# Deeper look-ahead and reordered stages in the first two phases of the fast GNN path, with the shared pipeline helper generalised for the longer lead

A Trainium2 kernel in raw Bass, reviewed for correctness before it was run.

## The reference

~~~python
import numpy as np
import jax
import jax.numpy as jnp
def _softmax(x, axis=-1):
    return jax.nn.softmax(x, axis=axis)
def _gelu(x):
    return jax.nn.gelu(x, approximate=True)
def _silu(x):
    return jax.nn.silu(x)
def _sigmoid(x):
    return jax.nn.sigmoid(x)
def _layernorm(x, axis=-1, eps=1e-05):
    m = jnp.mean(x, axis=axis, keepdims=True)
    v = jnp.var(x, axis=axis, keepdims=True)
    return (x - m) / jnp.sqrt(v + eps)
def _scatter_add(tgt, idx, src, axis=0):
    return tgt.at[idx].add(src)
def _segment_sum(src, seg, n):
    return jax.ops.segment_sum(src, seg, n)
kernel_name = 'mk_gnn_resnorm_d2_gnn_r64_f6167a'
def setup_inputs(seed: int=0):
    np.random.seed(seed)
    _w = jnp.asarray
    def _rec_inputs():
        import jax
        import jax.numpy as jnp
        _gk = jax.random.key(seed)
        x = -0.000202 + 1 * jax.random.normal(jax.random.fold_in(_gk, 1), (50000, 128), jnp.float32)
        _s = jax.random.randint(jax.random.fold_in(_gk, 2), (6250,), 0, 50000, jnp.int32)
        _d = jax.random.randint(jax.random.fold_in(_gk, 3), (6250,), 0, 50000, jnp.int32)
        _loop = jnp.arange(50000, dtype=jnp.int32)
        src = jnp.concatenate([_s, _d, _loop])
        dst = jnp.concatenate([_d, _s, _loop])
        _o = jnp.argsort(dst, stable=True)
        src = src[_o]
        dst = dst[_o]
        return (x, src, dst)
    x, src, dst = _rec_inputs()
    def _L0_gnn_setup():
        import jax, jax.numpy as jnp
        import numpy as np
        N_NODES = 50000
        N_EDGES = 9375
        D = 128
        def _graphconv(h, src_idx, dst_idx, W, b, n_nodes):
            ones = jnp.ones_like(src_idx, dtype=h.dtype)
            deg_out = jax.ops.segment_sum(ones, src_idx, num_segments=n_nodes)
            deg_in = jax.ops.segment_sum(ones, dst_idx, num_segments=n_nodes)
            norm_src = jax.lax.rsqrt(jnp.maximum(deg_out, 1.0))
            norm_dst = jax.lax.rsqrt(jnp.maximum(deg_in, 1.0))
            hs = h * norm_src[:, None]
            msgs = hs[src_idx]
            agg = jax.ops.segment_sum(msgs, dst_idx, num_segments=n_nodes)
            return agg * norm_dst[:, None] @ W + b
        key = jax.random.key(seed)
        ks = jax.random.split(key, 6)
        x = jax.random.normal(ks[0], (N_NODES, D), dtype=jnp.float32)
        src_idx = jax.random.randint(ks[1], (N_EDGES,), 0, N_NODES, dtype=jnp.int64)
        dst_idx = jax.random.randint(ks[2], (N_EDGES,), 0, N_NODES, dtype=jnp.int64)
        W1 = jax.random.normal(ks[3], (D, D), dtype=jnp.float32) * (1.0 / np.sqrt(D))
        b1 = jnp.zeros((D,), dtype=jnp.float32)
        W2 = jax.random.normal(ks[4], (D, D), dtype=jnp.float32) * (1.0 / np.sqrt(D))
        b2 = jnp.zeros((D,), dtype=jnp.float32)
        return {'x': x, 'src_idx': src_idx, 'dst_idx': dst_idx, 'W1': W1, 'b1': b1, 'W2': W2, 'b2': b2}
    _L0_gnn_all = _L0_gnn_setup()
    _L0_gnn_in = {k: v for k, v in _L0_gnn_all.items() if k in ('W1', 'b1', 'W2', 'b2')}
    del _L0_gnn_all
    def _L1_gnn_setup():
        import jax, jax.numpy as jnp
        import numpy as np
        N_NODES = 50000
        N_EDGES = 12500
        D = 128
        def _mlp(h, W1, b1, W2, b2):
            return jax.nn.relu(h @ W1 + b1) @ W2 + b2
        key = jax.random.key(seed)
        ks = jax.random.split(key, 6)
        s = 0.05
        x = jax.random.normal(ks[0], (N_NODES, D), dtype=jnp.float32)
        edge_index = jax.random.randint(ks[1], (2, N_EDGES), 0, N_NODES, dtype=jnp.int64)
        We1 = jax.random.normal(ks[2], (2 * D, D), dtype=jnp.float32) * s
        be1 = jnp.zeros((D,), dtype=jnp.float32)
        We2 = jax.random.normal(ks[3], (D, D), dtype=jnp.float32) * s
        be2 = jnp.zeros((D,), dtype=jnp.float32)
        Wn1 = jax.random.normal(ks[4], (2 * D, D), dtype=jnp.float32) * s
        bn1 = jnp.zeros((D,), dtype=jnp.float32)
        Wn2 = jax.random.normal(ks[5], (D, D), dtype=jnp.float32) * s
        bn2 = jnp.zeros((D,), dtype=jnp.float32)
        return {'x': x, 'edge_index': edge_index, 'We1': We1, 'be1': be1, 'We2': We2, 'be2': be2, 'Wn1': Wn1, 'bn1': bn1, 'Wn2': Wn2, 'bn2': bn2}
    _L1_gnn_all = _L1_gnn_setup()
    _L1_gnn_in = {k: v for k, v in _L1_gnn_all.items() if k in ('We1', 'be1', 'We2', 'be2', 'Wn1', 'bn1', 'Wn2', 'bn2')}
    del _L1_gnn_all
    return {'x': x, 'src': src, 'dst': dst, 'L0_gnn_W1': _L0_gnn_in['W1'], 'L0_gnn_b1': _L0_gnn_in['b1'], 'L0_gnn_W2': _L0_gnn_in['W2'], 'L0_gnn_b2': _L0_gnn_in['b2'], 'L1_gnn_We1': _L1_gnn_in['We1'], 'L1_gnn_be1': _L1_gnn_in['be1'], 'L1_gnn_We2': _L1_gnn_in['We2'], 'L1_gnn_be2': _L1_gnn_in['be2'], 'L1_gnn_Wn1': _L1_gnn_in['Wn1'], 'L1_gnn_bn1': _L1_gnn_in['bn1'], 'L1_gnn_Wn2': _L1_gnn_in['Wn2'], 'L1_gnn_bn2': _L1_gnn_in['bn2']}
def reference(x, src, dst, L0_gnn_W1, L0_gnn_b1, L0_gnn_W2, L0_gnn_b2, L1_gnn_We1, L1_gnn_be1, L1_gnn_We2, L1_gnn_be2, L1_gnn_Wn1, L1_gnn_bn1, L1_gnn_Wn2, L1_gnn_bn2):
    import jax
    import jax.numpy as jnp
    def _L0_gnn_ref(x, src_idx, dst_idx, W1, b1, W2, b2):
        import jax, jax.numpy as jnp
        import numpy as np
        N_NODES = 50000
        N_EDGES = 9375
        D = 128
        def _graphconv(h, src_idx, dst_idx, W, b, n_nodes):
            ones = jnp.ones_like(src_idx, dtype=h.dtype)
            deg_out = jax.ops.segment_sum(ones, src_idx, num_segments=n_nodes)
            deg_in = jax.ops.segment_sum(ones, dst_idx, num_segments=n_nodes)
            norm_src = jax.lax.rsqrt(jnp.maximum(deg_out, 1.0))
            norm_dst = jax.lax.rsqrt(jnp.maximum(deg_in, 1.0))
            hs = h * norm_src[:, None]
            msgs = hs[src_idx]
            agg = jax.ops.segment_sum(msgs, dst_idx, num_segments=n_nodes)
            return agg * norm_dst[:, None] @ W + b
        n = x.shape[0]
        h = jax.nn.relu(_graphconv(x, src_idx, dst_idx, W1, b1, n))
        h = jax.nn.relu(_graphconv(h, src_idx, dst_idx, W2, b2, n))
        return h
    def _L1_gnn_ref(x, edge_index, We1, be1, We2, be2, Wn1, bn1, Wn2, bn2):
        import jax, jax.numpy as jnp
        import numpy as np
        N_NODES = 50000
        N_EDGES = 12500
        D = 128
        def _mlp(h, W1, b1, W2, b2):
            return jax.nn.relu(h @ W1 + b1) @ W2 + b2
        src = edge_index[0]
        dst = edge_index[1]
        e_in = jnp.concatenate([x[src], x[dst]], axis=-1)
        edge_new = _mlp(e_in, We1, be1, We2, be2)
        agg = jax.ops.segment_sum(edge_new, dst, num_segments=x.shape[0])
        mesh_new = _mlp(jnp.concatenate([x, agg], axis=-1), Wn1, bn1, Wn2, bn2)
        return x + mesh_new
    edge_index = jnp.stack([src, dst])
    x = _layernorm(x + _L0_gnn_ref(x, src, dst, L0_gnn_W1, L0_gnn_b1, L0_gnn_W2, L0_gnn_b2), axis=-1)
    x = _layernorm(x + _L1_gnn_ref(x, edge_index, L1_gnn_We1, L1_gnn_be1, L1_gnn_We2, L1_gnn_be2, L1_gnn_Wn1, L1_gnn_bn1, L1_gnn_Wn2, L1_gnn_bn2), axis=-1)
    return x
_drawn_inputs = setup_inputs
def setup_inputs(seed=0):
    import zlib
    import numpy as np
    out = dict(_drawn_inputs(seed))
    spreads = {'L0_gnn_b1': (0.0, 0.1),
     'L0_gnn_b2': (0.0, 0.1),
     'L1_gnn_be1': (0.0, 0.8),
     'L1_gnn_be2': (0.0, 0.54),
     'L1_gnn_bn1': (0.0, 0.433),
     'L1_gnn_bn2': (0.0, 0.1)}
    factors = {}
    for name, (base, spread) in spreads.items():
        noise = np.random.default_rng([zlib.crc32(name.encode()), seed]).standard_normal(out[name].shape)
        drawn = base * np.exp(spread * noise) if base else spread * noise
        out[name] = jnp.asarray(drawn.astype(out[name].dtype))
    for name, factor in factors.items():
        out[name] = (out[name] * factor).astype(out[name].dtype)
    return out
~~~

## The kernel before

This version passed the check below.

Parts that the change does not touch are left out, as marked.

~~~python
from contextlib import ExitStack
import concourse.bass as bass
from concourse import mybir
F32 = mybir.dt.float32
BF16 = mybir.dt.bfloat16
I32 = mybir.dt.int32
F16 = mybir.dt.float16
ALU = mybir.AluOpType
ACT = mybir.ActivationFunctionType
P = 128
EPS = 1e-5
def gnn(nc, x, src, dst, W1, b1, W2, b2, We1, be1, We2, be2, Wn1, bn1, Wn2, bn2, out):
    N, D = x.shape
    E = src.shape[0]
    EP = 125
    ET = E // EP
    assert EP * ET == E and D == P
    B = 4
    GN = B * P
    G = -(-N // GN)
    NP = G * GN
    LASTP = (N - (G - 1) * GN) // B
    assert LASTP * B == N - (G - 1) * GN and G % 2 == 0
    TRASH = N
    with ExitStack() as ctx:
        def sb(name, shape, dt=F32):
            return ctx.enter_context(nc.sbuf_tensor(name, shape, dt))
        def ps(name, shape, dt=F32):
            return ctx.enter_context(nc.psum_tensor(name, shape, dt))
        def own(name):
            return ctx.enter_context(nc.semaphore(name))
        def table(name, cols=D):
            return nc.dram_tensor(name, [NP, cols], F32, kind="Internal").ap()
# ... lines 34 to 36 left out
        norm_tab = nc.dram_tensor("norm_tab", [P * G * B, 1], F32, kind="Internal").ap()
        deg_tab = nc.dram_tensor("deg_tab", [G * B, P], F32, kind="Internal").ap()
        SLOTS = P
# ... lines 40 to 104 left out
        def sem(name):
            return ctx_sem.enter_context(nc.semaphore(name))
# ... lines 107 to 121 left out
        ctx_sem.close()
        def tiles(eng, body):
            body(0)
            with eng.Fori(1, ET) as t:
                body(t)
        def wait(eng, semaphore, value):
            if not (isinstance(value, int) and value <= 0):
                eng.wait_ge(semaphore, value)
        def groups(eng, body):
            body(0, 0, 0)
            body(1, 1, 0)
# ... lines 133 to 139 left out
        SLOTS = P
        HN = GN // 2
        T = 2 * G
        WIN = HN + SLOTS
        CS = 100
        CW = WIN + CS
        CL = (E - CW) // CS + 1
        KEY = 1 << 16
        win_tab = [nc.dram_tensor(f"win_tab{k}", [CL + 1, CW], I32, kind="Internal").ap() for k in range(2)]
        vpart_tab = nc.dram_tensor("vpart_tab", [6, D], BF16, kind="Internal").ap()
        deg16_tab = nc.dram_tensor("deg16_tab", [G * B, P], BF16, kind="Internal").ap()
# ... lines 151 to 243 left out
        LOADS = 2 + 8 + 2 + 4 + 2
        def v3(t):
            return t.rearrange("p (i d) -> p i d", i=B)
        class At:
            def __init__(self, g, r, u):
                self.g, self.r, self.u = g, r, u
                self.b = r % 2
        def pipeline(eng, body, lead, lag, peel=1):
            def fixed(j):
                def at(d):
                    g = j + d
                    return At(g, g % 4, g // 4) if 0 <= g < G else None
                return at
            def turning(i, jm):
                def at(d):
                    k = jm + d
                    return At(4 * i + k, k % 4, i + k // 4)
                return at
            for j in range(-lead, 4 * peel):
                body(fixed(j))
            with eng.Fori(peel, G // 4) as i:
                for jm in range(4):
                    body(turning(i, jm))
            for j in range(4 * (G // 4), G + lag):
                body(fixed(j))
        def after(eng, semaphore, at, back=0):
            wait(eng, semaphore, at.g + (1 - back))
        def landed(eng, semaphore, at, dmas=1, back=0):
            wait(eng, semaphore[at.r], at.u * (16 * dmas) + 16 * dmas * (1 - back))
        def tables_complete(eng, s):
            for r in range(4):
                eng.wait_ge(phases[s].stored[r], 16 * len(range(r, G, 4)))
        def slow_sync(sp):
            sp.wait_ge(zero_set, 1)
            nz = 0
            for t in agg_tab:
                tz = t.rearrange("(c p q) d -> c p (q d)", p=P, q=3584 // D)
                for c in range(tz.shape[0]):
                    sp.dma_start(tz[c], zero[:, :]).then_inc(zeroed, 16)
# ... lines 283 to 290 left out
            for s in range(3):
                sp.wait_ge(scattered, 16 * ET * (s + 1))
                if s == 2:
                    sp.wait_ge(tabs_saved, 16 * 5)
                def load(g, b, u, s=s):
                    wait(sp, group_out[b], s * (G // 2) + u)
                    sp.dma_start(ga[b][:, :, :], rows_of(agg_tab[s], g)).then_inc(a_in[s][b], 16)
                    if s == 1:
                        if isinstance(g, int) and g == G - 1:
                            sp.dma_start(gx[b][0:LASTP, :, :], x[(G - 1) * GN:N, :].rearrange("(p i) d -> p i d", i=B)).then_inc(x_in[s][b], 16)
                        else:
                            sp.dma_start(gx[b][:, :, :], x[bass.ds(g * GN, GN), :].rearrange("(p i) d -> p i d", i=B)).then_inc(x_in[s][b], 16)
                    if s == 2:
                        sp.dma_start(gx[b][:, :, :], rows_of(x1_tab, g)).then_inc(x_in[s][b], 16)
                        sp.dma_start(gd[b][:, :], deg_tab.rearrange("(g i) p -> g (i p)", i=B)[bass.ds(g, 1), :]).then_inc(d_in[b], 16)
                groups(sp, load)
        def slow_pool(pool):
# ... lines 308 to 311 left out
            for s in range(3):
# ... lines 313 to 315 left out
                def edges(t, s=s):
                    nc.gpsimd.tensor_copy(col[:, 0:1], src_i[:, bass.ds(t, 1)])
                    nc.gpsimd.tensor_copy(col[:, 1:2], dst_i[:, bass.ds(t, 1)])
                    nc.gpsimd.tensor_copy(col[:, 2:3], nidx_i[:, bass.ds(t, 1)]).then_inc(col_ready, 1)
                    pool.wait_ge(col_ready, t + 1 + s * ET)
                    pool.sem_inc(held, 1)
# ... lines 322 to 336 left out
        def slow_vector(dve, n, step):
# ... lines 338 to 375 left out
            for s in range(3):
                def edges(t, s=s, n0=n[0]):
                    wait(dve, comb_ready, t + s * ET)
                    wait(dve, scattered, 16 * t + s * ET * 16)
                    nc.vector.tensor_copy(dstB[:, :], dst_f[:, bass.ds(t, 1)].to_broadcast([EP, EP]))
                    nc.vector.tensor_copy(cnt[:, 2:3], dst_f[:, bass.ds(t, 1)]).then_inc(dst_spread, 1)
                    dve.wait_ge(dst_turned, t + 1 + s * ET)
                    dve.wait_ge(dst_spread, t + 1 + s * ET)
                    nc.vector.tensor_scalar(same[:, :], pA[0][0:EP, 0:EP], cnt[:, 2:3], None, ALU.is_equal).then_inc(same_ready, 1)
                    dve.wait_ge(same_ready, t + 1 + s * ET)
                    nc.vector.tensor_tensor_reduce(out=junk[:, :], in0=same[:, :], in1=lower[0:EP, 0:EP], scale=1.0, scalar=0.0,
# ... lines 387 to 394 left out
                    if s == 0:
                        dve.wait_ge(rows_in, 16 * t + 16)
                        dve.wait_ge(nrow_in, 16 * t + 16)
                        nc.vector.tensor_scalar(msg[:, :], rows[:, 0, :], nrow[:, 0:1], None, ALU.mult).then_inc(msg_ready, 1)
                    if s == 2:
                        dve.wait_ge(edge_mlp, t + 1)
                        nc.vector.tensor_tensor(msg[:, :], pC[0][0:EP, 0:D], be1b[0:EP, :], ALU.add).then_inc(edge_act, 1)
                        dve.wait_ge(edge_act, t + 1)
                        nc.vector.tensor_scalar(msg[:, :], msg[:, :], 0.0, None, ALU.max).then_inc(msg_ready, 1)
                    dve.wait_ge(summed, t + 1 + s * ET)
                    nc.vector.tensor_copy(comb[:, :], pD[0][0:EP, 0:D]).then_inc(comb_ready, 1)
                tiles(dve, edges)
# ... lines 407 to 413 left out
                def post(g, b, u, s=s, per=per, base=base):
# ... lines 415 to 430 left out
                    else:
                        dve.wait_ge(x_in[s][b], 16 * u + 16)
                        if s == 1:
                            link(nc.vector.scalar_tensor_tensor(y[b][:, :, :], z[b][:, :, :], 0.0, gx[b][:, :, :], ALU.max, ALU.add))
# ... lines 435 to 454 left out
        def slow_scalar(act):
            act.wait_ge(fuse_dve, 1)
            nc.scalar.activation(nsrc[:, :], nsrc[:, :], ACT.Sqrt).then_inc(norm_ready, 1)
            nc.scalar.activation(ndst[:, :], ndst[:, :], ACT.Sqrt).then_inc(norm_ready, 1)
            for s in range(3):
                if s:
                    act.wait_ge(loaded, 16 * LOADS)
                if s == 2:
                    def edges(t):
                        act.wait_ge(edge_turned, t + 1)
                        nc.scalar.copy(edT[:, :, :], pB[0][:, 0:2 * EP].rearrange("p (k e) -> p k e", k=2)).then_inc(edge_copied, 1)
                    tiles(act, edges)
                def pre(g, b, u, s=s):
                    act.wait_ge(turned, s * G + g + 1)
                    nc.scalar.copy(aT[b][:, :], pA[b][:, :]).then_inc(copied, 1)
                    if s == 2:
                        nc.scalar.copy(xT[b][:, :], pC[b][:, :]).then_inc(copied, 1)
                        act.wait_ge(mult, s * G + g + 1)
                        nc.scalar.activation(mT[b][:, :], pB[b][:, :], ACT.Relu, bias=bn1c[:, 0:1]).then_inc(hidden, 1)
                    if s:
                        act.wait_ge(var_ready, (s - 1) * G + g + 1)
                        nc.scalar.activation(sd[:, :], mv[:, :, 1], ACT.Sqrt, bias=eps[:, 0:1]).then_inc(sd_ready, 1)
                    act.wait_ge(group_out[b], s * (G // 2) + u + 1)
                    if s < 2:
                        act.dma_start(rows_of(hs_tab if s == 0 else x1_tab, g), go[b][:, :, :]).then_inc(stored[s][b], 16)
                    elif isinstance(g, int) and g == G - 1:
                        act.dma_start(out[(G - 1) * GN:N, :].rearrange("(p i) d -> p i d", i=B), go[b][0:LASTP, :, :]).then_inc(stored[s][b], 16)
                    else:
                        act.dma_start(out[bass.ds(g * GN, GN), :].rearrange("(p i) d -> p i d", i=B), go[b][:, :, :]).then_inc(stored[s][b], 16)
                groups(act, pre)
            for b in range(2):
                act.wait_ge(stored[2][b], 16 * (G // 2))
        def slow_tensor(pe):
# ... lines 488 to 510 left out
            for s in range(3):
                def edges(t, s=s):
                    pe.wait_ge(dst_spread, t + 1 + s * ET)
                    nc.tensor.transpose(pA[0][0:EP, 0:EP], dstB[:, :], ident[0:EP, 0:EP]).then_inc(dst_turned, 1)
                    if s == 2:
                        pe.wait_ge(rows_in, 16 * t + (16 + s * ET * 16))
# ... lines 517 to 521 left out
                        nc.tensor.matmul(pC[0][0:EP, 0:D], edT[:, 0, :], we1a[:, :], start=True, stop=False)
                        nc.tensor.matmul(pC[0][0:EP, 0:D], edT[:, 1, :], we1b[:, :], start=False, stop=True).then_inc(edge_mlp, 1)
                    pe.wait_ge(same_ready, t + 1 + s * ET)
                    if s == 1:
                        pe.wait_ge(rows_in, 16 * t + (16 + s * ET * 16))
                        m = rows[:, 0, :]
                    else:
                        pe.wait_ge(msg_ready, t + 1 + (ET if s == 2 else 0))
                        m = msg[:, :]
                    nc.tensor.matmul(pD[0][0:EP, 0:D], same[:, :], m, start=True, stop=True).then_inc(summed, 1)
                tiles(pe, edges)
                def mm(g, b, u, s=s):
                    wait(pe, group_out[b], s * (G // 2) + u)
                    pe.wait_ge(a_in[s][b], 16 * u + 16)
                    if s == 2:
                        pe.wait_ge(x_in[s][b], 16 * u + 16)
                    for i in range(B):
                        last = nc.tensor.transpose(pA[b][:, i * P:(i + 1) * P], ga[b][:, i, :], ident[:, :])
# ... lines 540 to 559 left out
        def fast_sync(sp):
            sp.wait_ge(f_norm, 2)
            sp.dma_start(norm_tab.rearrange("(p c) o -> p (c o)", p=P), nsrc[:, :]).then_inc(f_tabs, 16)
            sp.wait_ge(f_deg16, 4)
            for c in range(4):
                m = min(P, G * B - c * P)
                sp.dma_start(deg16_tab[c * P:c * P + m, :], degT16[0:m, c, :]).then_inc(f_tabs, 16)
            sp.wait_ge(f_parts, 1)
            sp.dma_start(vpart_tab.rearrange("(o k) d -> o k d", o=1), vparts[:, :, :]).then_inc(f_parts_in, 16)
            sp.wait_ge(f_parts_in, 16)
            sp.dma_start(vp3[:, :, :], vpart_tab.rearrange("(k v) d -> k v d", v=2)).then_inc(f_parts_in, 16)
            for s in range(3):
                ph = phases[s]
                if s:
                    tables_complete(sp, s - 1)
                if s == 2:
                    sp.wait_ge(f_tabs, 16 * 5)
                lag = 6
                def body(at, s=s, ph=ph, lag=lag):
                    g = at(0)
                    if g:
                        if s == 0:
                            after(sp, ph.hot_set, g, 4)
                        else:
                            after(sp, ph.posted, g, 4)
                            after(sp, ph.hid if s == 2 else ph.summed, g, 4)
                        sp.sem_inc(held, 1)
                        last = isinstance(g.g, int) and g.g == G - 1
                        for t, tab, arrived in ((fx, (x, hs_tab, x1_tab)[s], ph.x_in), (fx2, x, ph.x2_in)):
                            if t is fx2 and s != 1:
                                continue
                            if tab is x and last:
                                sp.dma_start(t[g.r][0:LASTP, :, :], x[(G - 1) * GN:N, :].rearrange("(p i) d -> p i d", i=B)).then_inc(arrived[g.r], 16)
                            else:
                                sp.dma_start(t[g.r][:, :, :], tab[bass.ds(g.g * GN, GN), :].rearrange("(p i) d -> p i d", i=B)).then_inc(arrived[g.r], 16)
                        if s == 2:
                            sp.dma_start(fd[g.r][:, :], deg16_tab.rearrange("(g i) p -> g (i p)", i=B)[bass.ds(g.g, 1), :].to_broadcast([3, GN])).then_inc(ph.d_in[g.r], 16)
                    g = at(-lag)
                    if g:
                        after(sp, ph.result, g)
                        sp.sem_inc(held, 1)
                        if s < 2:
                            sp.dma_start((hs_tab, x1_tab)[s][bass.ds(g.g * GN, GN), :].rearrange("(p i) d -> p i d", i=B), fo[g.r][:, :, :]).then_inc(ph.stored[g.r], 16)
                        elif isinstance(g.g, int) and g.g == G - 1:
                            sp.dma_start(out[(G - 1) * GN:N, :].rearrange("(p i) d -> p i d", i=B), fo[g.r][0:LASTP, :, :]).then_inc(ph.stored[g.r], 16)
                        else:
                            sp.dma_start(out[bass.ds(g.g * GN, GN), :].rearrange("(p i) d -> p i d", i=B), fo[g.r][:, :, :]).then_inc(ph.stored[g.r], 16)
                pipeline(sp, body, 0, lag, 2)
            tables_complete(sp, 2)
        def fast_pool(pool):
            for r in range(4):
                nc.gpsimd.memset(fr[r][:, :, :], 0.0).then_inc(f_clean, 1)
                nc.gpsimd.memset(fn[r][:, :], 0.0).then_inc(f_clean, 1)
            nc.gpsimd.memset(early_flat[:, 12 * CW:], 0.0).then_inc(f_clean, 1)
            pool.wait_ge(f_clean, 9)
# ... lines 615 to 621 left out
            for s in range(3):
# ... lines 623 to 625 left out
                n_rows = 4 if s == 2 else 2
                def body(at, s=s, ph=ph, n_rows=n_rows):
                    g = at(1)
                    if g:
# ... lines 630 to 635 left out
                    if g:
# ... lines 637 to 639 left out
                        for k in range(n_rows):
# ... lines 641 to 644 left out
                            nc.gpsimd.indirect_dma_start(out=dest, out_offset=None, in_=tab[:, :],
                                                         in_offset=bass.IndirectOffsetOnAxis(ap=fcol[g.r][:, k:k + 1], axis=0),
                                                         bounds_check=bound, oob_is_err=False).then_inc(ph.gathered[g.r], 16)
                pipeline(pool, body, 1, 0)
        def fast_vector(dve, n):
# ... lines 650 to 667 left out
            SHR, SHL, AND = ALU.logical_shift_right, ALU.logical_shift_left, ALU.bitwise_and
# ... lines 669 to 683 left out
            def hots(t, b, u):
                wait(dve, f_hist, t - 1)
                nc.vector.tensor_scalar(hot[b][:, 0, :], iota_b[:, 0:P], srow[:, :, :].rearrange("p h g -> p (h g)")[:, bass.ds(t, 1)], None, ALU.is_equal)
                nc.vector.tensor_scalar(hotc[b][:, 0, :], iota_c[:, :], scol[:, :, :].rearrange("p h g -> p (h g)")[:, bass.ds(t, 1)], None, ALU.is_equal).then_inc(f_hot, 1)
            hots(0, 0, 0)
            hots(1, 1, 0)
# ... lines 690 to 704 left out
            nc.vector.reciprocal(nsrc[:, :], deg_out[:, :])
            nc.vector.reciprocal(ndst[:, :], deg_in[:, :]).then_inc(f_recip, 1)
            dve.wait_ge(f_degt, 1)
            for c in range(4):
# ... lines 709 to 724 left out
            def per_group(v, g):
                return v[:, bass.ds(g.g * B, B)].rearrange("p (i o) -> p i o", o=1).to_broadcast([P, B, D])
            def bias(v):
                return v[:, :].rearrange("p (o d) -> p o d", o=1).to_broadcast([P, B, D])
            for s in range(3):
# ... lines 730 to 733 left out
                base = n[0]
                def hot_rows(g, s=s, ph=ph):
                    after(dve, ph.summed if s < 2 else ph.rsum, g, 2)
                    if s == 0:
                        dve.wait_ge(ph.x_in[g.r], 16 * g.u + 16)
                        nc.vector.tensor_tensor(v3(mT[g.b][:, :]), fx[g.r][:, :, :], per_group(nsrc, g), ALU.mult)
                    for h in range(2):
# ... lines 741 to 746 left out
                def post(g, s=s, ph=ph, link=link):
                    if s == 0:
                        after(dve, ph.scaled, g)
                        link(g, 1, nc.vector.tensor_tensor(z[g.b][:, :, :], z[g.b][:, :, :], bias(b1b), ALU.add))
                        wait(dve, ph.stored[g.r], 16 * g.u)
                        nc.vector.scalar_tensor_tensor(fo[g.r][:, :, :], z[g.b][:, :, :], 0.0, per_group(nsrc, g), ALU.max, ALU.mult).then_inc(ph.result, 1)
                        return
                    if s == 1:
                        after(dve, ph.scaled, g)
                        dve.wait_ge(ph.x2_in[g.r], 16 * g.u + 16)
                        link(g, 1, nc.vector.tensor_tensor(z[g.b][:, :, :], z[g.b][:, :, :], bias(b2b), ALU.add))
                        after(dve, ph.result, g, 4)
                        link(g, 2, nc.vector.scalar_tensor_tensor(fy[g.r][:, :, :], z[g.b][:, :, :], 0.0, fx2[g.r][:, :, :], ALU.max, ALU.add))
                    else:
                        after(dve, ph.outp, g)
                        link(g, 1, nc.vector.tensor_tensor(z[g.b][:, :, :], v3(pD[g.b][:, :]), bias(bn2b), ALU.add))
                        after(dve, ph.result, g, 4)
                        link(g, 2, nc.vector.scalar_tensor_tensor(fy[g.r][:, :, :], fx[g.r][:, :, :], 2.0, z[g.b][:, :, :], ALU.mult, ALU.add))
                    for i in range(B):
                        last = nc.vector.bn_stats(fst[g.r][:, i, :], fy[g.r][:, i, :])
                    link(g, 3, last)
                    dve.sem_inc(held_dve, 1)
                    for i in range(B):
                        last = nc.vector.bn_aggr(fmv[g.r][:, i, :], fst[g.r][:, i, :])
                    last.then_inc(ph.posted, 1)
                def invert(g, ph=ph):
                    after(dve, ph.rooted, g)
                    nc.vector.reciprocal(frs[g.r][:, :], fsd[g.r][:, :]).then_inc(ph.recip, 1)
                    after(dve, ph.recip, g)
                    nc.vector.scalar_tensor_tensor(fnm[g.r][:, :], fmv[g.r][:, :, 0], -1.0, frs[g.r][:, :], ALU.mult, ALU.mult).then_inc(ph.inverted, 1)
                def body(at, s=s, ph=ph):
                    if s == 2 and at(0):
                        g = at(0)
                        after(dve, ph.rsum, g)
                        after(dve, ph.scaled, g)
                        after(dve, ph.hid, g, 2)
                        nc.vector.tensor_tensor(aT[g.b][:, :], pC[0][:, :], fs[g.b][:, :], ALU.add).then_inc(ph.radd, 1)
                    if at(2):
                        hot_rows(at(2))
                    if at(0 if s < 2 else -1):
                        post(at(0 if s < 2 else -1))
                    if s and at(-1 if s < 2 else -2):
                        invert(at(-1 if s < 2 else -2))
                pipeline(dve, body, 2, (0, 1, 2)[s])
                n[0] += per * G
        def fast_scalar(act):
            act.wait_ge(f_recip, 1)
            nc.scalar.activation(nsrc[:, :], nsrc[:, :], ACT.Sqrt).then_inc(f_norm, 1)
            nc.scalar.activation(ndst[:, :], ndst[:, :], ACT.Sqrt).then_inc(f_norm, 1)
            act.wait_ge(f_norm, 2)
            act.wait_ge(loaded, 16 * LOADS)
            act.wait_ge(early_in, 16 * T)
            for s in range(3):
                ph = phases[s]
                if s:
                    tables_complete(act, s - 1)
                def normalise(g, ph=ph):
                    after(act, ph.inverted, g)
                    wait(act, ph.stored[g.r], 16 * g.u)
                    for i in range(B):
                        last = nc.scalar.activation(fo[g.r][:, i, :], fy[g.r][:, i, :], ACT.Identity,
                                                    scale=frs[g.r][:, i:i + 1], bias=fnm[g.r][:, i:i + 1])
                    last.then_inc(ph.result, 1)
                def root(g, ph=ph):
                    after(act, ph.posted, g)
                    nc.scalar.activation(fsd[g.r][:, :], fmv[g.r][:, :, 1], ACT.Sqrt, bias=eps[:, 0:1]).then_inc(ph.rooted, 1)
                def body(at, s=s, ph=ph, root=root, normalise=normalise):
                    g = at(2)
                    if s == 0 and g:
                        landed(act, ph.gathered, g, 2)
                        after(act, ph.summed, g, 2)
                        for h in range(2):
                            last = nc.scalar.activation(fm[g.b][:, h, :], early[:, bass.ds(g.g, 1), h, :].rearrange("p o d -> p (o d)"),
                                                        ACT.Identity, scale=fn[g.r][:, h:h + 1])
                        last.then_inc(ph.scaled_msg, 1)
                    g = at(1)
                    if g:
                        after(act, ph.summed, g)
                        if s < 2:
                            after(act, ph.mixed, g, 2)
                            nc.scalar.copy(aT[g.b][:, :], pA[g.b][:, :]).then_inc(ph.evacuated, 1)
                        else:
                            after(act, ph.hid, g, 2)
                            nc.scalar.copy(xT[g.b][:, :], pA[0][:, :])
                            nc.scalar.copy(fe[g.b][:, :], pA[1][:, :]).then_inc(ph.evacuated, 1)
                    if s == 2:
                        if at(-2):
                            root(at(-2))
                        if at(-3):
                            normalise(at(-3))
                        g = at(1)
                        if g:
                            after(act, ph.mixed, g)
                            after(act, ph.rsum, g, 2)
                            nc.scalar.activation(fm[g.b][:, :, :], pB[1][:, 0:2 * D].rearrange("p (h d) -> p h d", h=2), ACT.Relu)
                            after(act, ph.radd, g, 2)
                            nc.scalar.activation(fs[g.b][:, :], pB[0][:, :], ACT.Relu, bias=be1c[:, 0:1]).then_inc(ph.scaled, 1)
                        g = at(0)
                        if g:
                            after(act, ph.hid, g)
                            after(act, ph.outp, g, 2)
                            nc.scalar.activation(mT[g.b][:, :], pC[1][:, :], ACT.Relu, bias=bn1c[:, 0:1]).then_inc(ph.hidact, 1)
                        return
                    g = at(0)
                    if g:
                        after(act, ph.mixed, g)
                        after(act, ph.result if s == 0 else ph.posted, g, 2)
                        for i in range(B):
                            last = nc.scalar.activation(z[g.b][:, i, :], pB[g.b][:, i * D:(i + 1) * D], ACT.Identity,
                                                        scale=ndst[:, bass.ds(g.g * B + i, 1)])
                        last.then_inc(ph.scaled, 1)
                    if s == 1:
                        if at(-1):
                            root(at(-1))
                        if at(-2):
                            normalise(at(-2))
                pipeline(act, body, 2, (0, 2, 3)[s])
        def fast_tensor(pe):
            pe.wait_ge(keys_set, 1)
            for h in range(2):
                last = nc.tensor.transpose(pA[0][:, h * G:(h + 1) * G], keys[0:G, h, :], ident[0:G, 0:G])
            last.then_inc(keys_turned, 1)
            def hist(t, b, start=False, stop=False):
                pe.wait_ge(f_hot, t + 1)
                nc.tensor.matmul(pA[1][:, 0:G * B], hot[b][:, 0, :], hotc[b][:, 0, :], start=start, stop=stop).then_inc(f_hist, 1)
            hist(0, 0, start=True)
            hist(1, 1)
            with pe.Fori(1, T // 2 - 1) as i:
                hist(2 * i, 0)
                hist(2 * i + 1, 1)
            hist(T - 2, 0)
            hist(T - 1, 1, stop=True)
# ... lines 879 to 897 left out
            for s in range(3):
                ph = phases[s]
                if s:
                    tables_complete(pe, s - 1)
                def sums(dest, rows, g, first):
                    for h in range(2):
                        last = nc.tensor.matmul(halves(dest, h), rows[:, h, :], fhot[g.b][:, h, :].rearrange("p (i q) -> p i q", i=B),
                                                start=first and h == 0, stop=h == 1, skip_group_check=True)
                    return last
                def stage_a(g, s=s, ph=ph, sums=sums):
                    if s < 2:
                        after(pe, ph.hot_set, g)
                        pe.wait_ge(ph.x_in[g.r], 16 * g.u + 16)
                        if s == 0:
                            after(pe, ph.scaled_msg, g)
# ... lines 913 to 915 left out
                        for i in range(B):
                            nc.tensor.matmul(pA[g.b][:, i * P:(i + 1) * P], (v3(mT[g.b][:, :]) if s == 0 else fx[g.r])[:, i, :], ident[:, :],
                                             start=i == 0, stop=False, is_transpose=True, skip_group_check=True)
                        sums(pA[g.b], fr[g.r] if s else fm[g.b], g, False).then_inc(ph.summed, 1)
                        return
                    pe.wait_ge(ph.x_in[g.r], 16 * g.u + 16)
                    landed(pe, ph.gathered, g, 4)
                    after(pe, ph.evacuated, g, 1)
                    for i in range(B):
                        nc.tensor.transpose(pA[0][:, i * P:(i + 1) * P], fx[g.r][:, i, :], ident[:, :])
                        last = nc.tensor.transpose(pA[1][:, i * P:(i + 1) * P], fr[g.r][:, i, :], ident[:, :])
                    last.then_inc(ph.summed, 1)
                def stage_b(g, s=s, ph=ph):
                    after(pe, ph.evacuated, g)
                    if s < 2:
                        after(pe, ph.scaled, g, 2)
                        for i in range(B):
                            last = nc.tensor.matmul(pB[g.b][:, i * P:(i + 1) * P], aT[g.b][:, i * P:(i + 1) * P],
                                                    (w1 if s == 0 else w2)[:, :], start=True, stop=True)
                        last.then_inc(ph.mixed, 1)
                        return
                    after(pe, ph.scaled, g, 1)
                    nc.tensor.matmul(pB[0][:, :], wes[:, :], xT[g.b][:, :], start=True, stop=True)
                    for h in range(2):
                        m = pB[1][:, h * D:(h + 1) * D]
                        nc.tensor.matmul(m, onesb[0:3, :], vp3[:, 1, :], start=True, stop=False)
                        nc.tensor.matmul(m, fe[g.b][:, h * P:(h + 1) * P], we1a[:, :], start=False, stop=False)
                        last = nc.tensor.matmul(m, fe[g.b][:, (2 + h) * P:(3 + h) * P], we1b[:, :], start=False, stop=True)
                    last.then_inc(ph.mixed, 1)
                def body(at, s=s, ph=ph, stage_a=stage_a, stage_b=stage_b, sums=sums):
                    if at(1):
                        stage_a(at(1))
                    if s < 2:
                        if at(0):
                            stage_b(at(0))
                        return
                    g = at(0)
                    if g:
                        after(pe, ph.hot_set, g)
                        after(pe, ph.scaled, g)
                        after(pe, ph.radd, g, 1)
                        sums(pC[0], fm[g.b], g, True).then_inc(ph.rsum, 1)
                    g = at(-1)
                    if g:
                        after(pe, ph.hidact, g)
                        after(pe, ph.posted, g, 2)
                        for i in range(B):
                            last = nc.tensor.matmul(pD[g.b][:, i * P:(i + 1) * P], mT[g.b][:, i * P:(i + 1) * P], wn2[:, :], start=True, stop=True)
                        last.then_inc(ph.outp, 1)
                    if at(1):
                        stage_b(at(1))
                    g = at(0)
                    if g:
                        nc.tensor.matmul(pC[1][:, :], wn1a[:, :], xT[g.b][:, :], start=True, stop=False)
                        after(pe, ph.radd, g)
                        nc.tensor.matmul(pC[1][:, :], wf[:, :], aT[g.b][:, :], start=False, stop=False)
                        pe.wait_ge(ph.d_in[g.r], 16 * g.u + 16)
                        nc.tensor.matmul(pC[1][:, :], vp3[:, 0, :], fd[g.r][:, :], start=False, stop=True).then_inc(ph.hid, 1)
                pipeline(pe, body, 1, 1 if s == 2 else 0)
        block = ctx.enter_context(nc.Block())
        @block.sync
        def _(sp):
            sp.dma_start(src_i[:, :], src.rearrange("(p t) -> p t", p=EP)).then_inc(loaded, 16)
            sp.dma_start(dst_i[:, :], dst.rearrange("(p t) -> p t", p=EP)).then_inc(loaded, 16)
            for w, a in ((w1, W1), (w2, W2), (we1a, We1[0:P, :]), (we1b, We1[P:2 * P, :]), (we2, We2),
                         (wn1a, Wn1[0:P, :]), (wn1b, Wn1[P:2 * P, :]), (wn2, Wn2)):
                sp.dma_start(w[:, :], a).then_inc(loaded, 16)
            with nc.allow_non_contiguous_dma(reason="bias columns"):
                sp.dma_start(be2c[:, :], be2.rearrange("(p o) -> p o", o=1)).then_inc(loaded, 16)
                sp.dma_start(bn1c[:, :], bn1.rearrange("(p o) -> p o", o=1)).then_inc(loaded, 16)
            for w, a in ((b1b, b1), (b2b, b2), (be1b, be1), (bn2b, bn2)):
                sp.dma_start(w[:, :], a.rearrange("(o d) -> o d", o=1).to_broadcast([P, D])).then_inc(loaded, 16)
            with nc.allow_non_contiguous_dma(reason="bias columns"):
                sp.dma_start(be1c[:, :], be1.rearrange("(p o) -> p o", o=1)).then_inc(loaded, 16)
            sp.dma_start(be1r[:, :], be1.rearrange("(o d) -> o d", o=1)).then_inc(loaded, 16)
            sp.wait_ge(verdict_set, 1)
            regular = sp.value_load(regular_i[0:1, 0:1], min_val=0, max_val=1)
            with sp.If(regular == 1):
                fast_sync(sp)
            with sp.Else():
                slow_sync(sp)
        @block.gpsimd
        def _(pool):
# ... lines 999 to 1011 left out
            nc.gpsimd.memset(check[:, :], 0.0).then_inc(consts, 1)
            nc.gpsimd.iota(tile_first[:, :, :], [[HN, 2], [GN, G]], base=0, channel_multiplier=0, allow_small_or_imprecise_dtypes=True).then_inc(consts, 1)
            nc.gpsimd.iota(my_first[:, :], [[HN, 2]], base=0, channel_multiplier=GN, allow_small_or_imprecise_dtypes=True).then_inc(consts, 1)
            nc.gpsimd.iota(iota_b[:, :], [[1, HN]], base=0, channel_multiplier=0, allow_small_or_imprecise_dtypes=True).then_inc(consts, 1)
            pool.wait_ge(first_set, 1)
# ... lines 1017 to 1113 left out
_INS = ['x', 'src', 'dst', 'L0_gnn_W1', 'L0_gnn_b1', 'L0_gnn_W2', 'L0_gnn_b2', 'L1_gnn_We1', 'L1_gnn_be1', 'L1_gnn_We2',
        'L1_gnn_be2', 'L1_gnn_Wn1', 'L1_gnn_bn1', 'L1_gnn_Wn2', 'L1_gnn_bn2']
def kernel(**inputs):
# ... lines 1117 to 1122 left out
    for name in _INS:
        a = _np.ascontiguousarray(inputs[name])
        arrays[f"in_{name}_dram"] = a
        args.append(nc.dram_tensor(f"in_{name}_dram", a.shape, _mybir.dt.from_np(a.dtype), kind="ExternalInput").ap())
    args.append(nc.dram_tensor("out_0_dram", args[0].shape, F32, kind="ExternalOutput").ap())
# ... lines 1128 to 1131 left out
~~~

## The change

In phases 0 and 1, the change runs the one-hot rows, the message scaling and the PSUM evacuation one group further ahead, so that the Tensor engine waits less on the Scalar and Vector engines. The Scalar engine now scales the mixed result first, then evacuates group j+2 and prepares messages for j+3. The phase 1 residual load into `fx2` gets its own later slot, so the `fx` load no longer waits for `posted`. `pipeline` derives its rolled trip count from the lead, so a lead of 3 stays inside the 98 groups.

~~~diff
--- before.py
+++ after.py
@@ -260,12 +260,13 @@
                     return At(4 * i + k, k % 4, i + k // 4)
                 return at
             for j in range(-lead, 4 * peel):
                 body(fixed(j))
-            with eng.Fori(peel, G // 4) as i:
+            turns = (G - lead) // 4
+            with eng.Fori(peel, turns) as i:
                 for jm in range(4):
                     body(turning(i, jm))
-            for j in range(4 * (G // 4), G + lag):
+            for j in range(4 * turns, G + lag):
                 body(fixed(j))
         def after(eng, semaphore, at, back=0):
             wait(eng, semaphore, at.g + (1 - back))
         def landed(eng, semaphore, at, dmas=1, back=0):
@@ -574,27 +575,31 @@
                     tables_complete(sp, s - 1)
                 if s == 2:
                     sp.wait_ge(f_tabs, 16 * 5)
                 lag = 6
-                def body(at, s=s, ph=ph, lag=lag):
+                def load(g, rows, table, arrived):
+                    if table is x and isinstance(g.g, int) and g.g == G - 1:
+                        sp.dma_start(rows[g.r][0:LASTP, :, :], x[(G - 1) * GN:N, :].rearrange("(p i) d -> p i d", i=B)).then_inc(arrived[g.r], 16)
+                    else:
+                        sp.dma_start(rows[g.r][:, :, :], table[bass.ds(g.g * GN, GN), :].rearrange("(p i) d -> p i d", i=B)).then_inc(arrived[g.r], 16)
+                def body(at, s=s, ph=ph, lag=lag, load=load):
                     g = at(0)
                     if g:
                         if s == 0:
                             after(sp, ph.hot_set, g, 4)
+                        elif s == 1:
+                            after(sp, ph.summed, g, 4)
                         else:
                             after(sp, ph.posted, g, 4)
-                            after(sp, ph.hid if s == 2 else ph.summed, g, 4)
+                            after(sp, ph.hid, g, 4)
                         sp.sem_inc(held, 1)
-                        last = isinstance(g.g, int) and g.g == G - 1
-                        for t, tab, arrived in ((fx, (x, hs_tab, x1_tab)[s], ph.x_in), (fx2, x, ph.x2_in)):
-                            if t is fx2 and s != 1:
-                                continue
-                            if tab is x and last:
-                                sp.dma_start(t[g.r][0:LASTP, :, :], x[(G - 1) * GN:N, :].rearrange("(p i) d -> p i d", i=B)).then_inc(arrived[g.r], 16)
-                            else:
-                                sp.dma_start(t[g.r][:, :, :], tab[bass.ds(g.g * GN, GN), :].rearrange("(p i) d -> p i d", i=B)).then_inc(arrived[g.r], 16)
+                        load(g, fx, (x, hs_tab, x1_tab)[s], ph.x_in)
                         if s == 2:
                             sp.dma_start(fd[g.r][:, :], deg16_tab.rearrange("(g i) p -> g (i p)", i=B)[bass.ds(g.g, 1), :].to_broadcast([3, GN])).then_inc(ph.d_in[g.r], 16)
+                    if s == 1 and at(-1):
+                        after(sp, ph.posted, at(-1), 4)
+                        sp.sem_inc(held, 1)
+                        load(at(-1), fx2, x, ph.x2_in)
                     g = at(-lag)
                     if g:
                         after(sp, ph.result, g)
                         sp.sem_inc(held, 1)
@@ -780,15 +785,15 @@
                         after(dve, ph.rsum, g)
                         after(dve, ph.scaled, g)
                         after(dve, ph.hid, g, 2)
                         nc.vector.tensor_tensor(aT[g.b][:, :], pC[0][:, :], fs[g.b][:, :], ALU.add).then_inc(ph.radd, 1)
-                    if at(2):
-                        hot_rows(at(2))
+                    if at(3 if s < 2 else 2):
+                        hot_rows(at(3 if s < 2 else 2))
                     if at(0 if s < 2 else -1):
                         post(at(0 if s < 2 else -1))
                     if s and at(-1 if s < 2 else -2):
                         invert(at(-1 if s < 2 else -2))
-                pipeline(dve, body, 2, (0, 1, 2)[s])
+                pipeline(dve, body, 3 if s < 2 else 2, (0, 1, 2)[s])
                 n[0] += per * G
         def fast_scalar(act):
             act.wait_ge(f_recip, 1)
             nc.scalar.activation(nsrc[:, :], nsrc[:, :], ACT.Sqrt).then_inc(f_norm, 1)
@@ -809,59 +814,62 @@
                     last.then_inc(ph.result, 1)
                 def root(g, ph=ph):
                     after(act, ph.posted, g)
                     nc.scalar.activation(fsd[g.r][:, :], fmv[g.r][:, :, 1], ACT.Sqrt, bias=eps[:, 0:1]).then_inc(ph.rooted, 1)
-                def body(at, s=s, ph=ph, root=root, normalise=normalise):
-                    g = at(2)
-                    if s == 0 and g:
-                        landed(act, ph.gathered, g, 2)
-                        after(act, ph.summed, g, 2)
-                        for h in range(2):
-                            last = nc.scalar.activation(fm[g.b][:, h, :], early[:, bass.ds(g.g, 1), h, :].rearrange("p o d -> p (o d)"),
-                                                        ACT.Identity, scale=fn[g.r][:, h:h + 1])
-                        last.then_inc(ph.scaled_msg, 1)
+                def evacuate(g, s=s, ph=ph):
+                    after(act, ph.summed, g)
+                    if s < 2:
+                        after(act, ph.mixed, g, 2)
+                        nc.scalar.copy(aT[g.b][:, :], pA[g.b][:, :]).then_inc(ph.evacuated, 1)
+                    else:
+                        after(act, ph.hid, g, 2)
+                        nc.scalar.copy(xT[g.b][:, :], pA[0][:, :])
+                        nc.scalar.copy(fe[g.b][:, :], pA[1][:, :]).then_inc(ph.evacuated, 1)
+                def messages(g, ph=ph):
+                    landed(act, ph.gathered, g, 2)
+                    after(act, ph.summed, g, 2)
+                    for h in range(2):
+                        last = nc.scalar.activation(fm[g.b][:, h, :], early[:, bass.ds(g.g, 1), h, :].rearrange("p o d -> p (o d)"),
+                                                    ACT.Identity, scale=fn[g.r][:, h:h + 1])
+                    last.then_inc(ph.scaled_msg, 1)
+                def body(at, s=s, ph=ph, root=root, normalise=normalise, evacuate=evacuate, messages=messages):
+                    if s < 2:
+                        g = at(0)
+                        if g:
+                            after(act, ph.mixed, g)
+                            after(act, ph.result if s == 0 else ph.posted, g, 2)
+                            for i in range(B):
+                                last = nc.scalar.activation(z[g.b][:, i, :], pB[g.b][:, i * D:(i + 1) * D], ACT.Identity,
+                                                            scale=ndst[:, bass.ds(g.g * B + i, 1)])
+                            last.then_inc(ph.scaled, 1)
+                        if at(2):
+                            evacuate(at(2))
+                        if s == 0 and at(3):
+                            messages(at(3))
+                        if s == 1 and at(-1):
+                            root(at(-1))
+                        if s == 1 and at(-2):
+                            normalise(at(-2))
+                        return
+                    if at(1):
+                        evacuate(at(1))
+                    if at(-2):
+                        root(at(-2))
+                    if at(-3):
+                        normalise(at(-3))
                     g = at(1)
                     if g:
-                        after(act, ph.summed, g)
-                        if s < 2:
-                            after(act, ph.mixed, g, 2)
-                            nc.scalar.copy(aT[g.b][:, :], pA[g.b][:, :]).then_inc(ph.evacuated, 1)
-                        else:
-                            after(act, ph.hid, g, 2)
-                            nc.scalar.copy(xT[g.b][:, :], pA[0][:, :])
-                            nc.scalar.copy(fe[g.b][:, :], pA[1][:, :]).then_inc(ph.evacuated, 1)
-                    if s == 2:
-                        if at(-2):
-                            root(at(-2))
-                        if at(-3):
-                            normalise(at(-3))
-                        g = at(1)
-                        if g:
-                            after(act, ph.mixed, g)
-                            after(act, ph.rsum, g, 2)
-                            nc.scalar.activation(fm[g.b][:, :, :], pB[1][:, 0:2 * D].rearrange("p (h d) -> p h d", h=2), ACT.Relu)
-                            after(act, ph.radd, g, 2)
-                            nc.scalar.activation(fs[g.b][:, :], pB[0][:, :], ACT.Relu, bias=be1c[:, 0:1]).then_inc(ph.scaled, 1)
-                        g = at(0)
-                        if g:
-                            after(act, ph.hid, g)
-                            after(act, ph.outp, g, 2)
-                            nc.scalar.activation(mT[g.b][:, :], pC[1][:, :], ACT.Relu, bias=bn1c[:, 0:1]).then_inc(ph.hidact, 1)
-                        return
+                        after(act, ph.mixed, g)
+                        after(act, ph.rsum, g, 2)
+                        nc.scalar.activation(fm[g.b][:, :, :], pB[1][:, 0:2 * D].rearrange("p (h d) -> p h d", h=2), ACT.Relu)
+                        after(act, ph.radd, g, 2)
+                        nc.scalar.activation(fs[g.b][:, :], pB[0][:, :], ACT.Relu, bias=be1c[:, 0:1]).then_inc(ph.scaled, 1)
                     g = at(0)
                     if g:
-                        after(act, ph.mixed, g)
-                        after(act, ph.result if s == 0 else ph.posted, g, 2)
-                        for i in range(B):
-                            last = nc.scalar.activation(z[g.b][:, i, :], pB[g.b][:, i * D:(i + 1) * D], ACT.Identity,
-                                                        scale=ndst[:, bass.ds(g.g * B + i, 1)])
-                        last.then_inc(ph.scaled, 1)
-                    if s == 1:
-                        if at(-1):
-                            root(at(-1))
-                        if at(-2):
-                            normalise(at(-2))
-                pipeline(act, body, 2, (0, 2, 3)[s])
+                        after(act, ph.hid, g)
+                        after(act, ph.outp, g, 2)
+                        nc.scalar.activation(mT[g.b][:, :], pC[1][:, :], ACT.Relu, bias=bn1c[:, 0:1]).then_inc(ph.hidact, 1)
+                pipeline(act, body, (3, 2, 1)[s], (0, 2, 3)[s])
         def fast_tensor(pe):
             pe.wait_ge(keys_set, 1)
             for h in range(2):
                 last = nc.tensor.transpose(pA[0][:, h * G:(h + 1) * G], keys[0:G, h, :], ident[0:G, 0:G])
@@ -942,14 +950,16 @@
                         nc.tensor.matmul(m, fe[g.b][:, h * P:(h + 1) * P], we1a[:, :], start=False, stop=False)
                         last = nc.tensor.matmul(m, fe[g.b][:, (2 + h) * P:(3 + h) * P], we1b[:, :], start=False, stop=True)
                     last.then_inc(ph.mixed, 1)
                 def body(at, s=s, ph=ph, stage_a=stage_a, stage_b=stage_b, sums=sums):
-                    if at(1):
-                        stage_a(at(1))
                     if s < 2:
                         if at(0):
                             stage_b(at(0))
+                        if at(2):
+                            stage_a(at(2))
                         return
+                    if at(1):
+                        stage_a(at(1))
                     g = at(0)
                     if g:
                         after(pe, ph.hot_set, g)
                         after(pe, ph.scaled, g)
@@ -970,9 +980,9 @@
                         after(pe, ph.radd, g)
                         nc.tensor.matmul(pC[1][:, :], wf[:, :], aT[g.b][:, :], start=False, stop=False)
                         pe.wait_ge(ph.d_in[g.r], 16 * g.u + 16)
                         nc.tensor.matmul(pC[1][:, :], vp3[:, 0, :], fd[g.r][:, :], start=False, stop=True).then_inc(ph.hid, 1)
-                pipeline(pe, body, 1, 1 if s == 2 else 0)
+                pipeline(pe, body, 2 if s < 2 else 1, 1 if s == 2 else 0)
         block = ctx.enter_context(nc.Block())
         @block.sync
         def _(sp):
             sp.dma_start(src_i[:, :], src.rearrange("(p t) -> p t", p=EP)).then_inc(loaded, 16)
~~~

## The check

The check is the build for the chip, then a run in the instruction-level simulator with its race detector on. The run must end, and the outputs must be finite and agree with the reference within bounds. The ways it can end:

A. it passes
B. a data race: two accesses to the same memory (SBUF, PSUM or DRAM) that nothing orders, a PSUM bank conflict among them
C. a semaphore race: a wait that different increments can meet, or an increment or clear that is not ordered with a wait and can change what the wait sees
D. deadlock or hang: instructions wait on each other for ever, whether the build finds the cycle, the simulator stops, or the run times out
E. NaN or inf turns up in an output or on the way
F. wrong values: finite, but they differ from the reference by more than the check allows
G. a read of memory that was never written or still holds another tile's data, or an access out of bounds
H. the build refuses the kernel: no space, an operand or instruction that the hardware rules do not allow, or a check of the builder such as low-precision accumulation
I. the chip stops the program with an error

## The review, before the run

The numbers are N = 50000, GN = 512, G = 98 and LASTP = 84.

**Loop bounds.** `turns = (G - lead) // 4` gives 24 for leads 0, 1 and 2, and 23 for lead 3. With lead 3 the last rolled trip is i = 22, jm = 3, which reaches group 4*22+6 = 94. The tail `range(4 * turns, G + lag)` starts at 92 and covers 95 to 97 with fixed indices. The old bound would have reached group 98. Negative offsets still give the right slot: d = -1 at jm = 0 yields r = 3 and u = i-1. Every group is visited once per stage.

**Tensor engine.** The old order for s < 2 was a0 a1 b0 a2 b1 a3. The new body, `stage_b(at(0))` then `stage_a(at(2))` with lead 2, emits the same stream. `stage_b(j)` waits for `evacuated(j)` before `stage_a(j+2)` overwrites `pA[b]`, so that bank is safe even without the hidden waits. `pB[b]` is guarded by `after(pe, ph.scaled, g, 2)`.

**Scalar engine, phase 0.** The stream is now z(j), e(j+2), m(j+3).
- `aT[b]` is rewritten after `mixed(g-2)`.
- `fm[b]` is rewritten after `summed(g-2)`.
- `z[b]` is rewritten after `result(g-2)`.
- e(j+2) needs a(j+2), which needs m(j+2) from body j-1 and b(j), which needs e(j) from body j-2. All are earlier, so there is no cycle. At start, m0, e0, m1, e1, m2, z0 resolves.

**Scalar engine, phase 1.** `root(j-1)` now follows e(j+2). DVE's `invert(j-1)` needs that root, and e(j+2) needs `hot_set(j+2)`. DVE issues that in body j-1, ahead of `invert(j-1)` in body j. This is the tightest new loop and it closes.

**Vector engine.** `hot_rows(j+3)` waits for `summed(j+1)`, which protects `fhot[b]` and `mT[b]`. That sum needs no post later than post(j-3) in phase 0. The `post` chain and its `link` counts keep their order.

**Sync engine, phase 1.** `fx` is read only by `stage_a`, so `after(sp, ph.summed, g, 4)` is enough. `fx2` is read only in `post`, and its load waits `after(sp, ph.posted, at(-1), 4)`. Each load waits on a consumer that already waited for the previous arrival, so two DMAs never share an `x_in[r]` or `x2_in[r]` value in flight. Slot 1 of `x2_in` receives 25 loads (1, 5, …, 97), which is 400. The wait for group 97 is 16*24+16 = 400. Group 97's residual loads at j = 98 in the fixed tail, so the integer test picks the LASTP form.

SP body j+2 must supply `x_in(j+2)`. The preceding body asks for `posted(j-4)` and `result(j-5)`, both produced before Scalar body j. In phase 0, `x_in(j+3)` sits behind `result(j-4)`, also earlier than DVE body j.

**Across phases.** Scalar, Tensor and Sync all keep `tables_complete`. DVE's last posts imply that the last sums are done, so refilling `fhot` is safe. Phase 2 bodies are unchanged; the Scalar lead fell from 2 to 1 only because j = -2 did nothing there.

**Numerics and operands.** No instruction's arithmetic, shape or dtype changes. Stale rows above LASTP in the last group are as before.

**Least trust.** The hidden Pool waits before each gather deserve the least trust. A wait for `summed` or `scaled_msg` four groups back is fine. A phase 1 wait for `result(g-4)` would close a cycle, because `normalise(j-2)` now follows e(j+2). Normalising does not read `fr` or `fcol`, so such a wait is unlikely.

Chances: A 0.90, B 0.03, C 0.01, D 0.04, E 0.003, F 0.007, G 0.005, H 0.003, I 0.002.

Forecast: A.

## The result

The version passed the check.

## Which parts matter

Each of these was run through the same check:

- the change without its part at lines 264 to 267 (from `with eng.Fori(peel, G // 4) as i:`) of the kernel before: was refused by the build ("IndexError: For AP AP { tensor: Py(0x7f564fa584a0), offset: Int(0), ap: BoxedI64Pairs([[392, 128], [1, 392]]), const_val: None, runtime_checks: RuntimeChecks(None), dep_tracking_offset: None }, index DynSlice(start=RuntimeValue(val=BinaryOp(left=RuntimeValue(val=BinaryOp(left=RuntimeValue(val=BinaryOp(left=RuntimeValue(val=RegisterHandles(handles=(RegisterHandle(name="DVE_DVE_pipeline_fori_2517_i_snap_2520", engine=DVE),)), min_val=1, max_val=23, guaranteed_mod_val=0, out_of_modulus=1), right=RuntimeValue(val=4, min_val=4, max_val=4, guaranteed_mod_val=0")
- the change without its part at lines 578 to 597 (from `def body(at, s=s, ph=ph, lag=lag):`) of the kernel before: passed the check
- the change without its part at lines 790 to 863 (from `pipeline(dve, body, 2, (0, 1, 2)[s])`) of the kernel before: was refused by the build ("IndexError: For AP AP { tensor: Py(0x7fceccc50400), offset: Int(0), ap: BoxedI64Pairs([[392, 128], [1, 392]]), const_val: None, runtime_checks: RuntimeChecks(None), dep_tracking_offset: None }, index DynSlice(start=RuntimeValue(val=BinaryOp(left=RuntimeValue(val=BinaryOp(left=RuntimeValue(val=BinaryOp(left=RuntimeValue(val=RegisterHandles(handles=(RegisterHandle(name="DVE_DVE_pipeline_fori_2513_i_snap_2516", engine=DVE),)), min_val=1, max_val=23, guaranteed_mod_val=0, out_of_modulus=1), right=RuntimeValue(val=4, min_val=4, max_val=4, guaranteed_mod_val=0")

## Why

**Loop bounds.** This place is pinned down by runs. With G = 98, `turns = (G - lead) // 4` gives 24 for leads 0, 1 and 2, and 23 for lead 3. A lead of 3 therefore reaches at most 4*22 + 3 + 3 = 94 in the rolled loop, and `range(4 * turns, G + lag)` takes the rest with the `0 <= g < G` test.

With the old `G // 4` bound the last trip is i = 23, so `hot_rows` would ask for group 4*23 + 3 + 3 = 98. In phase 0 its `per_group(nsrc, g)` would then start at column 392 of a 392-column tensor. The build refused that version with an IndexError on a DVE register with `max_val=23` and an access pattern of 392 columns. The printed text is cut off before the offset, so naming `nsrc` is a deduction.

**Lead argument and body offset.** Without lines 790 to 863, `pipeline(dve, body, 2, ...)` drives a body that still asks for `at(3)`. Then `turns` is 24 again, group 98 is reached, and the build refused it the same way. That version would also have started at j = -2 with group 1 and skipped `hot_rows` for group 0 (not run).

**PSUM `pA[b]`.** The Tensor body issues `stage_b(at(0))` before `stage_a(at(2))`. `stage_b(j)` first runs `after(pe, ph.evacuated, g)`, so the Scalar copy of group j is finished before group j+2 overwrites that bank. In `pB[b]`, `after(pe, ph.scaled, g, 2)` does the same.

**Scalar order in phase 0.** The body scales z(j), evacuates j+2, then prepares messages for j+3. Evacuation of j+2 waits for `summed`, and that sum waits for `scaled_msg` of j+2. Those messages were made in body j-1.

Had `messages` asked for `at(2)` in this same place after the evacuation, the evacuation of j+2 would stand before the messages of j+2 on one engine. It would wait for the Tensor sum, which waits for those messages: a hang (not run).

**Two-deep buffers.** `hot_rows(j+3)` waits for `summed` of j+1, the last reader of that `fhot[b]`. `fm[b]` has the same wait in `messages`. `z[b]` waits for `result` or `posted` two groups back. `aT[b]` waits for `mixed` two groups back.

**Loads of `fx` and `fx2`.** In phase 1 `fx` is read by `stage_a`, whose last matmul raises `summed`, so `after(sp, ph.summed, g, 4)` protects a slot reused four groups later. `fx2` is read in `post`, and `after(sp, ph.posted, at(-1), 4)` protects it. Slot 1 receives 25 loads, 400 in all, which equals the wait 16*24 + 16 for group 97.

Group 97 of `fx2` loads at j = 98, in the unrolled tail. There `g.g` is an integer and the `LASTP` form is chosen.

The version without lines 578 to 597 passed, so the split load is not needed to pass it. The old combined load also fits the deeper look-ahead.

**Not settled.** No run isolates the Tensor edit, the Scalar reorder or the DVE offset alone; the run without lines 790 to 863 also put back the old Scalar body. The Pool waits and part of `stage_a` are in omitted lines, so only the passing runs vouch for them. No timing is shown, so any gain in speed is unproven.

## On a chip

No chip run is shown. The Trainium skill's page "PSUM — Partial Sum Buffer" says that two engines in one bank and quadrant at once raise an error and can return wrong data, so on hardware the `summed`, `evacuated`, `mixed` and `scaled` waits guard `pA` and `pB` against that. Whether the deeper look-ahead saves time there rests on nothing shown.

## The review in hindsight

The forecast was right. The deciding step was the loop count: "`turns = (G - lead) // 4` gives 24 for leads 0, 1 and 2, and 23 for lead 3", with the remark that "The old bound would have reached group 98." Two runs with parts left out were refused by the build on a DVE index whose trip register goes up to 23, which agrees with that count.

The cycle checks on the Scalar and Sync engines agree with the pass. The finding that `summed` alone guards `fx` is also consistent with it.

The review placed least trust in the Pool waits, which are in omitted lines, and judged a wait that would close a cycle unlikely. The pass bears that out.

One thing it could have added: the lead passed to `pipeline` must be at least the largest offset used in the body. One of the refused runs was such a mismatch, and the `at(3 if s < 2 else 2)` line beside the `pipeline(dve, ...)` call shows the pairing.

## What to carry to other kernels

When a software pipeline gets a longer look-ahead, compute the largest index of the rolled loop as last trip times the unroll, plus inner step, plus offset, and compare it with the number of groups. Check that the lead handed to the loop helper is at least the largest offset its body uses. The run with the old trip bound and the run with the old lead were each refused by the build with an IndexError. A part of a change that loosens a wait or moves a load may be unnecessary for correctness, as the passing run without the split load shows, so judge it separately.
